# A change to a kernel

A Trainium2 kernel in raw Bass for eight cores. Each change is traced through the code before it is run; then its result is given, and at the end why.

## The inputs

From the reference program:

~~~python
kernel_name = 'mk_perceiver_d1_seqx_r2_bfb7d6'
~~~

The reference program's inputs, by name, type and shape, before any split over the cores:

~~~text
x: float32 [16, 64, 512]
ctx_768: float32 [16, 512, 384]
L0_xattn_Wq: float32 [512, 512]
L0_xattn_bq: float32 [512]
L0_xattn_Wk: float32 [384, 512]
L0_xattn_bk: float32 [512]
L0_xattn_Wv: float32 [384, 512]
L0_xattn_bv: float32 [512]
L0_xattn_Wo: float32 [512, 512]
L0_xattn_bo: float32 [512]
L0_attn_w_qkv: float32 [512, 3072]
L0_attn_w_out: float32 [1024, 512]
L0_attn_b_out: float32 [512]
L0_attn_ln_gamma: float32 [512]
L0_attn_ln_beta: float32 [512]
L0_ffn_W_fc: float32 [2048, 512]
L0_ffn_b_fc: float32 [2048]
L0_ffn_A_fc: float32 [16, 512]
L0_ffn_B_fc: float32 [2048, 16]
L0_ffn_W_proj: float32 [512, 2048]
L0_ffn_b_proj: float32 [512]
L0_ffn_A_proj: float32 [16, 2048]
L0_ffn_B_proj: float32 [512, 16]
~~~

## The kernel

This version passes the check below. Parts that the changes do not touch are left out, as marked.

~~~python
from contextlib import ExitStack
import numpy as np
import concourse.bass as bass
from concourse import mybir
from concourse.alu_op_type import AluOpType as ALU
ACT = mybir.ActivationFunctionType
F32 = mybir.dt.float32
F32R = mybir.dt.float32r
I32 = mybir.dt.int32
X, XY = mybir.AxisListType.X, mybir.AxisListType.XY
CORES = 8
P = 128
DMA = 16
BANK = 512
SBUF_FROM, SBUF_TO = 16512, 229144
B, Q, S, D, C = 2, 64, 512, 512, 384
TOK = B * Q
DC, CC, SC = D // P, C // P, S // P
HEADS, LHEADS, DH = 16, 32, 32
PAIRS = HEADS // 2
INNER = LHEADS * DH
G = INNER // P
F = 2048
FT = F // P
R = 16
LR = 32
SCALE = DH ** -0.5
CLAMP = 10000.0
REST = 1792
RESTS = 14
RING = 6
VW = DH + 1
NANS = B * PAIRS + RESTS // 2
QMAX = 127.0
MAGIC = 1.5 * 2.0 ** 23
LORA = 2.0
NORM_EPS = (1e-5, 1e-5, 1e-6, 1e-5)
PIECES = (4, 5, 0, 1, 2, 3)
class Arena:
    def __init__(self, nc, at, to):
        self.nc, self.at, self.to = nc, at, to
    def place(self, name, shape, dtype=F32):
        size = 4 * int(np.prod(shape[1:]))
        t = self.nc.alloc_sbuf_tensor_at(name, shape, dtype, offset=self.at)
        self.last = self.at
        self.at += -(-size // 32) * 32
        assert self.at <= self.to, (name, self.at, self.to)
        return t
    def over(self, name, shape, dtype):
        return self.nc.alloc_sbuf_tensor_at(name, shape, dtype, offset=self.last)
def perceiver(nc, a, out):
    with ExitStack() as st:
        def sem(name):
            return st.enter_context(nc.semaphore(name))
        pairs = [st.enter_context(nc.psum_tensor(f"banks{i}", [P, 2, BANK], F32)) for i in range(4)]
        keep = Arena(nc, SBUF_FROM, SBUF_TO)
        place = keep.place
        resid = place("resid", [P, D])
        ident = place("ident", [P, P])
        ones = place("ones", [P, P])
        xn = place("xn", [P, D])
# ... lines 62 to 64 left out
        bout_row, bo_row, gamma_row, beta_row = (row_biases[LR * i:LR * i + 1, :] for i in range(4))
# ... lines 66 to 69 left out
        stats, moments, rstd = place("stats", [P, 2, 6]), place("moments", [P, 2]), place("rstd", [P, 1])
# ... lines 71 to 143 left out
        lscore_banks = (pairs[0], pairs[3])
        norm_banks = (O_ps[1], T_ps[0])
        y_banks, y2_banks = (O_ps[0], T_ps[1]), (U[0], U[1])
        wk_loaded, ctx0_loaded = [sem(f"wk_loaded{i}") for i in range(3)], [sem(f"ctx0_loaded{c}") for c in range(CC)]
        ctx1_loaded, wv_loaded, x_loaded, wq_loaded, wo_loaded = (sem(n) for n in ("ctx1_loaded", "wv_loaded", "x_loaded", "wq_loaded", "wo_loaded"))
        cols_loaded, rows_loaded, rows_copied = sem("cols_loaded"), sem("rows_loaded"), sem("rows_copied")
        rest_loaded, rest_seen = [sem(f"rest_loaded{i}") for i in range(RING)], sem("rest_seen")
        wqkv_loaded, wout_loaded = [sem(f"wqkv_loaded{i}") for i in range(6)], sem("wout_loaded")
        wfc_loaded, wpj_loaded = [sem(f"wfc_loaded{i}") for i in range(4)], [sem(f"wpj_loaded{i}") for i in range(4)]
        lora_loaded, bfc_loaded, bpj_loaded, stored = sem("lora_loaded"), sem("bfc_loaded"), sem("bpj_loaded"), sem("stored")
        ident_ready, ones_set, consts_set = sem("ident_ready"), sem("ones_set"), sem("consts_set")
        wk_high, wk_low, ctx_high, ctx_low, wv_high, wv_low = (sem(n) for n in ("wk_high", "wk_low", "ctx_high", "ctx_low", "wv_high", "wv_low"))
        mean_ready = sem("mean_ready")
        half_seen, moments_ready, eps_added, rstd_ready, xn_ready, xn_turned, xnT_ready = sem("half_seen"), sem("moments_ready"), sem("eps_added"), sem("rstd_ready"), sem("xn_ready"), sem("xn_turned"), sem("xnT_ready")
        q_ready, bq_scaled, q_biased, q_is_high, q_spread = sem("q_ready"), sem("bq_scaled"), sem("q_biased"), sem("q_is_high"), sem("q_spread")
        unit_ready, k_high, k_low, v_ready = sem("unit_ready"), sem("k_high"), sem("k_low"), sem("v_ready")
        scores_ready, rawmax_ready, max_ready, exp_done, clamped = (sem(n) for n in ("scores_ready", "rawmax_ready", "max_ready", "exp_done", "clamped"))
        turned, pv_ready, sum_inverted, out_taken = (sem(n) for n in ("turned", "pv_ready", "sum_inverted", "out_taken"))
        probs_copied = sem("probs_copied")
        nan_step, nan_summed = sem("nan_step"), sem("nan_summed")
        uniform_summed, uniform_copied, uniform_turned, uniform_ready, outs_turned, at_biased, at_ready = (sem(n) for n in ("uniform_summed", "uniform_copied", "uniform_turned", "uniform_ready", "outs_turned", "at_biased", "at_ready"))
        y_ready, x_ready, beta_added, rows_spread = sem("y_ready"), sem("x_ready"), sem("beta_added"), sem("rows_spread")
        piece_ready, piece_copied, lvals_zeroed, lvals_ready = (sem(n) for n in ("piece_ready", "piece_copied", "lvals_zeroed", "lvals_ready"))
        lscores_ready, lmax_ready, shifted, lexp_done = (sem(n) for n in ("lscores_ready", "lmax_ready", "shifted", "lexp_done"))
        lsum_ready, lsum_inverted, lnormed, lturned, lturned_copied, lpv_ready, louts_ready = (sem(n) for n in ("lsum_ready", "lsum_inverted", "lnormed", "lturned", "lturned_copied", "lpv_ready", "louts_ready"))
        y2_ready, y2_step = sem("y2_ready"), sem("y2_step")
        part_seen, wmax_ready, max_spread, allmax_turned, allmax_ready, scale_step = (sem(n) for n in ("part_seen", "wmax_ready", "max_spread", "allmax_turned", "allmax_ready", "scale_step"))
        fc_rounded, fc_ready, pj_ready = sem("fc_rounded"), sem("fc_ready"), sem("pj_ready")
        fc_last_ready, pj_rounded = sem("fc_last_ready"), sem("pj_rounded")
        a_high, a_low, bfc_high, bpj_high, bfc_low, bpj_low = (sem(n) for n in ("a_high", "a_low", "bfc_high", "bpj_high", "bfc_low", "bpj_low"))
        u_ready, u_step, u_packed, u_summed = (sem(n) for n in ("u_ready", "u_step", "u_packed", "u_summed"))
        xT_is_high, xT_is_low = sem("xT_is_high"), sem("xT_is_low")
        h_ready, gelu_done, h_turned, h_is_high, h_is_low = (sem(n) for n in ("h_ready", "gelu_done", "h_turned", "h_is_high", "h_is_low"))
        hscale_ready, unscale_ready, unscale_turned = sem("hscale_ready"), sem("unscale_ready"), sem("unscale_turned")
        halves_set, half_out, z_ready, o_ready = sem("halves_set"), sem("half_out"), sem("z_ready"), sem("o_ready")
        block = st.enter_context(nc.Block())
        UNITS = [(kind, 0, u) for kind in ("keys", "values") for u in range(DC)]
        UNITS += [("values", 1, 0), ("keys", 1, 0), ("values", 1, 1), ("values", 1, 2), ("keys", 1, 1), ("values", 1, 3), ("keys", 1, 2), ("keys", 1, 3)]
        BESIDE = {0: 6, 1: 7, 3: 8, 4: 9, 5: 10, 6: 11, 7: 12, 8: 13, 9: 14, 11: 15}
        SEEN_BESIDE = {0: 0, 1: 2, 3: 4, 5: 6, 6: 8, 8: 10, 10: 12}
        SPLIT_BESIDE = {1: (0,), 2: (1, 2)}
        WK_PARTS = slice(0, P), slice(P, 2 * P), slice(2 * P, D)
        def own(e):
            return slice(64 * e, 64 * e + 64)
        def unit_bank(w):
            return (U + S_ps)[w] if w < DC else U[w % 2]
        def used_up(w):
            kind, b, u = UNITS[w]
            return (k_low, 2 * (4 * b + u + 1)) if kind == "keys" else (v_ready, 4 * b + u + 1)
        def seen(i):
            return rest_seen, i // 2 + 1
        def buffer(i):
            return rest[(i + 2) % RING]
        def output_half(i):
            return slice((1 - i) * D // 2, (2 - i) * D // 2)
        def by_chunk(ap):
            return ap.rearrange("p (c n) -> p c n", c=4)
        def turned_norm(half):
            return norm_banks[half][:, 0:2 * P].rearrange("p (c n) -> p c n", c=2)
        def latent_values(k, b, e):
            to = lvals[b][64 * e:64 * e + 64, 8 * k:8 * k + 8, e, :]
            return to, S_ps[k][64 * b:64 * b + 64, :].rearrange("p (j e d) -> p j e d", j=8, e=2)[:, :, e, :]
        def all_maxima(w):
            return (S_ps[1], S_ps[0])[w][:, 0:P]
        def octet(o):
            return lprobs[:, 4 * (o // 2):4 * (o // 2) + 4, 2 * (o % 2):2 * (o % 2) + 2, :]
        def queries(r):
            return qT[32 * r:32 * r + 32].rearrange("p c (b q) -> p c b q", b=B)
        def placed_queries(t, r, at_rows):
            by_half = t[32 * at_rows:32 * at_rows + 32].rearrange("p (c i) b n -> p c i b n", i=2)
            return by_half[:, :, r // 2, :, (r % 2) * Q:(r % 2 + 1) * Q]
        def high_queries(r, at_rows):
            return placed_queries(q_high, r, at_rows)
        def low_queries(r):
            return placed_queries(q_low, r, r)
        @block.sync
        def _(sp):
# ... lines 221 to 223 left out
            sp.dma_start(wk_raw[:, :, WK_PARTS[1]], a["wk"][:, :, WK_PARTS[1]]).then_inc(wk_loaded[1], DMA)
            sp.dma_start(resid[:], a["x"]).then_inc(x_loaded, DMA)
            sp.dma_start(wk_raw[:, :, WK_PARTS[2]], a["wk"][:, :, WK_PARTS[2]]).then_inc(wk_loaded[2], DMA)
            sp.dma_start(col_biases[:], a["col_biases"]).then_inc(cols_loaded, DMA)
            sp.dma_start(wq[:], a["wq"]).then_inc(wq_loaded, DMA)
            sp.dma_start(wv_raw[:], a["wv"]).then_inc(wv_loaded, DMA)
            sp.dma_start(ctx_raw[1][:], a["ctx"][:, 1]).then_inc(ctx1_loaded, DMA)
            sp.dma_start(row_biases[0:P:LR, :], a["rows"]).then_inc(rows_loaded, DMA)
            for i in range(RESTS):
                if i >= RING:
# ... lines 234 to 254 left out
            for i in range(2):
                sp.wait_ge(o_ready, i + 1)
                cols = output_half(i)
                sp.dma_start(out[:, cols], o_rows[:, cols]).then_inc(stored, DMA)
            sp.wait_ge(stored, 2 * DMA)
        @block.gpsimd
        def _(pool):
            pool.memset(ident[:], 0.0).then_inc(ident_ready, 1)
            pool.wait_ge(ident_ready, 1)
            pool.affine_select(out=ident[:], in_=ident[:], compare_op=ALU.not_equal, fill=1.0, base=0,
                               pattern=[[-1, P]], channel_multiplier=1).then_inc(ident_ready, 1)
            pool.memset(q_high[:].bitcast(F32), 0.0).then_inc(consts_set, 1)
            pool.memset(q_low[:].bitcast(F32), 0.0).then_inc(consts_set, 1)
            pool.memset(power[:], -0.5).then_inc(consts_set, 1)
            pool.memset(lowest[:], -CLAMP).then_inc(consts_set, 1)
            for b in range(B):
                pool.memset(vals[b][:, :, :, DH:VW], 1.0).then_inc(consts_set, 1)
            pool.wait_ge(consts_set, 6)
            def invert_deviation(k):
                pool.wait_ge(eps_added, k + 1)
                pool.tensor_tensor(rstd[:], variance[:], power[:], ALU.pow).then_inc(rstd_ready, 1)
            invert_deviation(0)
            invert_deviation(1)
            pool.wait_ge(xn_ready, 4)
            pool.wait_ge(pv_ready, B * PAIRS)
            for b in range(B):
                pool.memset(lvals[b][:], 0.0).then_inc(lvals_zeroed, 1)
            pool.wait_ge(rows_copied, 2)
            pool.tensor_tensor(resid[:], resid[:], beta_rows[:], ALU.add).then_inc(beta_added, 1)
            def lnormalise(o):
                pool.wait_ge(lsum_inverted, o + 1)
                pool.tensor_tensor(octet(o), octet(o), rowsum[o % 2][:].unsqueeze(3).to_broadcast((P, 4, 2, Q)), ALU.mult).then_inc(lnormed, 1)
            def fc_whole(i):
                pool.wait_ge(fc_rounded, 2 * i + 2)
                pool.tensor_scalar(wfc[:, i, :], wfc_raw[:, i, :], -MAGIC, 1.0, ALU.add, ALU.mult).then_inc(fc_ready, 1)
            lnormalise(0)
            lnormalise(1)
            fc_whole(0)
            lnormalise(2)
            lnormalise(3)
            fc_whole(1)
            fc_whole(2)
            invert_deviation(2)
            invert_deviation(3)
            pool.wait_ge(rstd_ready, 4)
            pool.wait_ge(bpj_high, 1)
            rows = slice(2 * LR, 3 * LR)
            pool.tensor_tensor(b_pj[rows], bpj_raw[rows], b_pj[rows].bitcast(F32), ALU.subtract).then_inc(bpj_low, 1)
        @block.scalar
        def _(act):
            def unit(w):
                kind, b, u = UNITS[w]
                act.wait_ge(unit_ready, w + 1)
                if kind == "keys":
                    for e in range(2):
                        act.activation(keys[b][own(e), 2 * u + e, :], unit_bank(w)[own(e), :], ACT.Identity, bias=bk[own(e), u:u + 1]).then_inc(k_high, 1)
                else:
                    act.copy(vals[b][:, u, :, 0:DH], unit_bank(w)[:].rearrange("p (h d) -> p h d", h=HEADS)).then_inc(v_ready, 1)
            def take_norm(k):
                for half in range(2):
                    act.wait_ge(xn_turned, 2 * k + half + 1)
                    act.copy(xnT[:, 2 * half:2 * half + 2, :], turned_norm(half)).then_inc(xnT_ready, 1)
            def exponentials(n):
                act.wait_ge(max_ready, n + 1)
                if n >= 2:
                    act.wait_ge(turned, n - 1)
                act.activation(bounds[n % 2][:], lowest[:], ACT.Exp, bias=negmax[n % 2][:])
                act.activation(probs[n % 2][:], S_ps[n % 2][:], ACT.Exp, bias=negmax[n % 2][:],
                               accum_out=nansum[:, n:n + 1]).then_inc(exp_done, 1)
            def high_keys_weights(part):
                act.wait_ge(wk_loaded[part], DMA)
                act.copy(wkh[:, :, WK_PARTS[part]], wk_raw[:, :, WK_PARTS[part]]).then_inc(wk_high, 1)
            high_keys_weights(0)
            for c in range(CC):
# ... lines 329 to 337 left out
            act.wait_ge(wv_loaded, DMA)
            act.copy(wvh[:], wv_raw[:]).then_inc(wv_high, 1)
            act.wait_ge(q_ready, 1)
            act.wait_ge(bq_scaled, 1)
# ... lines 342 to 345 left out
            for r in range(4):
                act.copy(high_queries(r, r), queries(r)).then_inc(q_is_high, 1)
                if r == 1:
                    unit(3)
            unit(4)
            def copy_turned(n):
                act.wait_ge(turned, n + 1)
                if n >= 2:
                    act.wait_ge(pv_ready, n - 1)
                act.copy(probsT[n % 2][:], T_ps[n % 2][:]).then_inc(probs_copied, 1)
            def high_context(c):
                act.activation(cth[1][:, c, :], ctx_raw[1][:, c, :], ACT.Copy, accum_out=ctxsum[:, c, 1:2]).then_inc(ctx_high, 1)
            unit(5)
            act.wait_ge(ctx1_loaded, DMA)
            for n in range(B * PAIRS):
                exponentials(n)
                if n >= 1:
                    copy_turned(n - 1)
                if n in BESIDE:
                    unit(BESIDE[n])
                for c in SPLIT_BESIDE.get(n, ()):
                    high_context(c)
            copy_turned(B * PAIRS - 1)
            act.wait_ge(rows_spread, 1)
            act.copy(gamma_rows[:], U[0][:]).then_inc(rows_copied, 1)
            take_norm(1)
            act.wait_ge(rows_spread, 2)
            act.copy(beta_rows[:], U[1][:]).then_inc(rows_copied, 1)
            def piece(k):
                act.wait_ge(piece_ready, k + 1)
                i = (0, 2, 1, 3)[k]
                act.copy(qkT[:, 4 * i:4 * i + 4, :], by_chunk((S_ps + T_ps)[k][:])).then_inc(piece_copied, 1)
            def values(k):
                act.wait_ge(piece_ready, 5 + k)
                act.wait_ge(lvals_zeroed, B)
                for b, e in ((0, 0), (0, 1), (1, 0), (1, 1)):
                    to, bank = latent_values(k, b, e)
                    act.copy(to, bank).then_inc(lvals_ready, 1)
            def lexp(o):
                act.wait_ge(shifted, o + 1)
                heads = octet(o).rearrange("p g r k -> p g (r k)")
                act.activation(heads, heads, ACT.Exp, scale=SCALE).then_inc(lexp_done, 1)
            def copy_lturned(o):
                act.wait_ge(lturned, o + 1)
                act.copy(lprobsT[:, 4 * o:4 * o + 4, :], by_chunk(T_ps[o % 2][:])).then_inc(lturned_copied, 1)
            def take_louts(half):
                act.wait_ge(lpv_ready, half + 1)
                act.copy(louts[:, 4 * half:4 * half + 4, :], by_chunk(S_ps[half][:])).then_inc(louts_ready, 1)
            def fc_round(i, halves=(0, 1)):
                cols = slice(halves[0] * F // 2, (halves[-1] + 1) * F // 2)
                act.activation(wfc_raw[:, i, cols], wfc_raw[:, i, cols], ACT.Copy, scale=winv[:, 0:1], bias=MAGIC).then_inc(fc_rounded, len(halves))
            def pj_round(i):
                act.activation(wpj_raw[:, 4 * i:4 * i + 4, 0:D], wpj_raw[:, 4 * i:4 * i + 4, 0:D], ACT.Copy, scale=winv[:, 1:2], bias=MAGIC).then_inc(pj_rounded, 1)
# ... lines 399 to 415 left out
            act.wait_ge(lora_loaded, DMA)
            act.copy(aT[:, :, 0:R], aT_raw[:, 0:DC]).then_inc(a_high, 1)
            act.copy(wpj[:, :, D:D + R], aT_raw[:, DC:]).then_inc(a_high, 1)
            copy_lturned(2)
            copy_lturned(3)
# ... lines 421 to 424 left out
            for half in range(2):
                act.copy(b_fc[:, half * F // 2:(half + 1) * F // 2], bfc_raw[:, half * F // 2:(half + 1) * F // 2]).then_inc(bfc_high, 1)
            act.wait_ge(bpj_loaded, DMA)
            act.copy(b_pj[:], bpj_raw[:]).then_inc(bpj_high, 1)
            act.wait_ge(scale_step, 6)
            pj_round(0)
            pj_round(1)
            for half in range(2):
                act.wait_ge(xn_turned, 4 + half + 1)
                act.copy(xT_high[:, 2 * half:2 * half + 2, :], turned_norm(half)).then_inc(xT_is_high, 1)
            pj_round(2)
            pj_round(3)
            act.activation(no_use[:], ident[:, 0:1], ACT.Gelu)
            def gelu(k):
                act.wait_ge(h_ready, k + 1)
                act.activation(h_rows[:, k * BANK:(k + 1) * BANK], (U + S_ps)[k][:], ACT.Gelu, scale=hscale[:]).then_inc(gelu_done, 1)
            def high(k):
                act.wait_ge(h_turned, k + 1)
                act.copy(h_high[:, 4 * k:4 * k + 4, :], by_chunk((T_ps + U)[k][:])).then_inc(h_is_high, 1)
            act.wait_ge(hscale_ready, 1)
            gelu(0)
# ... lines 446 to 453 left out
        def _(dve):
            def half_statistics(src, half):
                dve.bn_stats(stats[:, half, :], src).then_inc(half_seen, 1)
            def moments_of_halves(k):
                dve.wait_ge(half_seen, 2 * k + 2)
                dve.bn_aggr(moments[:], stats[:]).then_inc(moments_ready, 1)
                dve.wait_ge(moments_ready, k + 1)
                dve.tensor_scalar(variance[:], moments[:, 1:2], NORM_EPS[k], None, ALU.add).then_inc(eps_added, 1)
            def normalise():
                for half in range(2):
                    cols = slice(half * D // 2, (half + 1) * D // 2)
                    dve.tensor_scalar(xn[:, cols], resid[:, cols], moments[:, 0:1], rstd[:], ALU.subtract, ALU.mult).then_inc(xn_ready, 1)
            def low(dst, raw, high, done):
                dve.tensor_tensor(dst, raw, high.bitcast(F32), ALU.subtract).then_inc(done, 1)
            def unit(w):
                kind, b, u = UNITS[w]
                if kind == "keys":
                    dve.wait_ge(k_high, 2 * (4 * b + u + 1))
                    for e in range(2):
                        dve.scalar_tensor_tensor(keys[b][own(1 - e), 2 * u + e, :], unit_bank(w)[own(e), :], bk[own(e), u:u + 1],
                                                 keys[b][own(e), 2 * u + e, :].bitcast(F32), ALU.add, ALU.subtract).then_inc(k_low, 1)
            def see_rest(i):
                first, second = buffer(i), buffer(i + 1)
                for n in (i, i + 1):
                    dve.wait_ge(rest_loaded[(n + 2) % RING], (n // RING + 1) * DMA)
                at_k = B * PAIRS + i // 2
                dve.scalar_tensor_tensor(first[:], first[:], 0.0, second[:], ALU.mult, ALU.mult, accum_out=nansum[:, at_k:at_k + 1]).then_inc(rest_seen, 1)
            dve.memset(ones[:], 1.0).then_inc(ones_set, 1)
            def low_keys_weights(part):
                dve.wait_ge(wk_high, part + 1)
                low(wkl[:, :, WK_PARTS[part]], wk_raw[:, :, WK_PARTS[part]], wkh[:, :, WK_PARTS[part]], wk_low)
# ... lines 485 to 496 left out
            dve.wait_ge(cols_loaded, DMA)
            dve.tensor_scalar(bqs[:], bq, SCALE, None, ALU.mult).then_inc(bq_scaled, 1)
            unit(0)
            unit(1)
# ... lines 501 to 503 left out
            for r in range(4):
                dve.wait_ge(q_is_high, r + 1)
                dve.tensor_tensor(low_queries(r), queries(r), high_queries(r, r).bitcast(F32), ALU.subtract).then_inc(q_spread, 1)
                dve.tensor_copy(high_queries(r, r ^ 2), high_queries(r, r).bitcast(F32)).then_inc(q_spread, 1)
                if r == 1:
                    unit(3)
            def maximum(n):
                dve.wait_ge(scores_ready, n + 1)
                dve.tensor_reduce(rawmax[n % 2][:], S_ps[n % 2][:], X, ALU.max, negate=True).then_inc(rawmax_ready, 1)
                dve.wait_ge(rawmax_ready, n + 1)
                if n >= 2:
                    dve.wait_ge(exp_done, n - 1)
                dve.tensor_scalar(negmax[n % 2][:], rawmax[n % 2][:], CLAMP, -CLAMP, ALU.min, ALU.max).then_inc(max_ready, 1)
            def clamp(n):
                dve.wait_ge(exp_done, n + 1)
                dve.tensor_scalar(probs[n % 2][:], probs[n % 2][:], 1.0, bounds[n % 2][:], ALU.min, ALU.max).then_inc(clamped, 1)
            def take_outputs(g):
                b, half = g // 2, g % 2
                dve.wait_ge(pv_ready, 4 * g + 4)
                o = O_ps[g % 2][:, 0:4 * VW].rearrange("p (j d) -> p j d", j=4)
                dve.reciprocal(rsum[:], o[:, :, DH]).then_inc(sum_inverted, 1)
                dve.wait_ge(sum_inverted, g + 1)
                dst = outs[:, b, half * P:(half + 1) * P].rearrange("p (h e) -> p h e", h=4)
                dve.tensor_tensor(dst, o[:, :, 0:DH], rsum[:].unsqueeze(2).to_broadcast((P, 4, DH)), ALU.mult).then_inc(out_taken, 1)
            def bias_outputs(g):
                b, half = g // 2, g % 2
                chunks = slice(2 * half, 2 * half + 2)
                dve.wait_ge(outs_turned, g + 1)
                dve.tensor_tensor(at[:, chunks, b, :], U[b][:, half * P:(half + 1) * P].rearrange("p (k q) -> p k q", k=2),
                                  bv[:, chunks].unsqueeze(2).to_broadcast((P, 2, Q)), ALU.add).then_inc(at_biased, 1)
            def choose(chunks, batches):
                shape = (P, chunks.stop - chunks.start, batches.stop - batches.start, Q)
                dve.copy_predicated(at[:, chunks, batches], T_ps[0][:, 0:1].bitcast(I32).unsqueeze(1).unsqueeze(2).to_broadcast(shape),
                                    uniform[:, chunks, batches].unsqueeze(3).to_broadcast(shape)).then_inc(at_ready, 1)
            N = B * PAIRS
            maximum(0)
            for n in range(N):
# ... lines 541 to 550 left out
                if n == 2:
                    dve.tensor_scalar(ctxmean[:], ctxsum[:], 1.0 / S, None, ALU.mult).then_inc(mean_ready, 1)
                    dve.wait_ge(mean_ready, 1)
                    dve.tensor_copy(mean_parts[:, :, 0, :], ctxmean[:]).then_inc(mean_ready, 1)
                    dve.wait_ge(mean_ready, 2)
                    low(mean_parts[:, :, 1, :], ctxmean[:], mean_parts[:, :, 0, :], mean_ready)
                    dve.wait_ge(ident_ready, 2)
                    dve.tensor_tensor(both_parts[:], ident[0:2 * B, 0:B], ident[0:2 * B, B:2 * B], ALU.add).then_inc(mean_ready, 1)
                if n % 4 == 2 and n > 4:
                    take_outputs(n // 4 - 1)
# ... lines 561 to 563 left out
                if n == 5:
                    dve.wait_ge(uniform_turned, 1)
                    dve.tensor_tensor(uniform[:], O_ps[1][:, 0:DC * B].rearrange("p (k b) -> p k b", k=DC), bv.unsqueeze(2).to_broadcast((P, DC, B)), ALU.add).then_inc(uniform_ready, 1)
                if n == 14:
                    bias_outputs(0)
                    bias_outputs(1)
            dve.wait_ge(exp_done, N)
            dve.wait_ge(rest_seen, RESTS // 2)
            dve.tensor_tensor(isnan[:], nansum[:], nansum[:], ALU.not_equal).then_inc(nan_step, 1)
            dve.wait_ge(nan_step, 1)
            dve.tensor_reduce(anynan[:], isnan[:], X, ALU.max).then_inc(nan_step, 1)
            bias_outputs(2)
            dve.wait_ge(nan_summed, 1)
            dve.wait_ge(uniform_ready, 1)
            dve.wait_ge(at_biased, 3)
            choose(slice(0, 2), slice(0, 2))
            choose(slice(2, 4), slice(0, 1))
            take_outputs(3)
            bias_outputs(3)
            dve.wait_ge(at_biased, 4)
            choose(slice(2, 4), slice(1, 2))
            for half in range(2):
                cols = slice(half * D // 2, (half + 1) * D // 2)
                dve.wait_ge(y_ready, half + 1)
                dve.tensor_tensor(resid[:, cols], y_banks[half][:, 0:D // 2], resid[:, cols], ALU.add).then_inc(x_ready, 1)
                dve.wait_ge(x_ready, half + 1)
                half_statistics(resid[:, cols], half)
            moments_of_halves(1)
            dve.wait_ge(rstd_ready, 2)
            normalise()
            def lmaximum(o):
                dve.wait_ge(lscores_ready, o + 1)
                s = lscore_banks[o % 2].rearrange("p r (g k) -> p r g k", g=G)[:, :, 4 * (o // 2):4 * (o // 2) + 4, :]
                dve.tensor_reduce(rowmax[o % 2][:], s, X, ALU.max).then_inc(lmax_ready, 1)
                dve.wait_ge(lmax_ready, o + 1)
                dve.tensor_tensor(octet(o).rearrange("p g r k -> p r g k"), s, rowmax[o % 2][:].unsqueeze(3).to_broadcast((P, 2, 4, Q)), ALU.subtract).then_inc(shifted, 1)
            def lsum(o):
                dve.wait_ge(lexp_done, o + 1)
                if o >= 2:
                    dve.wait_ge(lnormed, o - 1)
                dve.tensor_reduce(rowsum[o % 2][:], octet(o), X, ALU.add).then_inc(lsum_ready, 1)
                dve.wait_ge(lsum_ready, o + 1)
                dve.reciprocal(rowsum[o % 2][:], rowsum[o % 2][:]).then_inc(lsum_inverted, 1)
            def part_max(w, i, raw, loaded, axes=X):
                dve.wait_ge(loaded, DMA)
                dve.tensor_reduce(absmax[:, w, i:i + 1], raw, axes, ALU.max, apply_absolute_value=True).then_inc(part_seen, 1)
            def fc_part(i):
                part_max(0, i, wfc_raw[:, i, :], wfc_loaded[i])
            def fc_last_whole():
                dve.wait_ge(fc_rounded, 8)
                dve.tensor_scalar(wfc[:, 3, :], wfc_raw[:, 3, :], MAGIC, None, ALU.subtract).then_inc(fc_last_ready, 1)
            def pj_whole(i):
                dve.wait_ge(pj_rounded, i + 1)
                dve.tensor_scalar(wpj[:, 4 * i:4 * i + 4, 0:D], wpj_raw[:, 4 * i:4 * i + 4, 0:D], MAGIC, None, ALU.subtract).then_inc(pj_ready, 1)
            def pj_part(i):
                part_max(1, i, wpj_raw[:, 4 * i:4 * i + 4, 0:D], wpj_loaded[i], XY)
            def whole_max(w):
                dve.wait_ge(part_seen, 4 * w + 4)
                dve.tensor_reduce(wmax[:, w:w + 1], absmax[:, w, :], X, ALU.max).then_inc(wmax_ready, 1)
                dve.wait_ge(wmax_ready, w + 1)
                dve.tensor_scalar(spread_max[:], ident[:], wmax[:, w:w + 1], None, ALU.mult).then_inc(max_spread, 1)
            def scales(w):
                dve.wait_ge(allmax_turned, w + 1)
                dve.tensor_reduce(allmax[:, w:w + 1], all_maxima(w), X, ALU.max).then_inc(allmax_ready, 1)
                dve.wait_ge(allmax_ready, w + 1)
                dve.tensor_scalar(wscale[:, w:w + 1], allmax[:, w:w + 1], 1.0 / QMAX, None, ALU.mult).then_inc(scale_step, 1)
                dve.wait_ge(scale_step, 3 * w + 1)
                dve.reciprocal(winv[:, w:w + 1], wscale[:, w:w + 1]).then_inc(scale_step, 1)
                dve.wait_ge(scale_step, 3 * w + 2)
                dve.tensor_scalar(wtwice[:, w:w + 1], winv[:, w:w + 1], LORA, None, ALU.mult).then_inc(scale_step, 1)
            def low_rows(k):
                dve.wait_ge(bfc_high, k + 1)
                rows, cols = slice(2 * LR, 3 * LR), slice(k * F // 2, (k + 1) * F // 2)
                low(b_fc[rows, cols], bfc_raw[rows, cols], b_fc[rows, cols], bfc_low)
            for i in range(4):
                fc_part(i)
# ... lines 640 to 648 left out
            lsum(3)
            for i in range(3):
                pj_part(i)
            dve.wait_ge(a_high, 2)
            low(aT[:, :, R:2 * R], aT_raw[:, 0:DC], aT[:, :, 0:R], a_low)
            low(wpj[:, :, D + R:D + 2 * R], aT_raw[:, DC:], wpj[:, :, D:D + R], a_low)
            pj_part(3)
            whole_max(1)
            scales(1)
            for half in range(2):
                dve.wait_ge(y2_ready, half + 1)
                half_statistics(y2_banks[half][:, 0:D // 2], half)
            moments_of_halves(2)
            dve.wait_ge(rows_copied, 1)
            for half in range(2):
                cols = slice(half * D // 2, (half + 1) * D // 2)
                dve.scalar_tensor_tensor(y_rows[:, cols], y2_banks[half][:, 0:D // 2], moments[:, 0:1], gamma_rows[:, cols], ALU.subtract, ALU.mult).then_inc(y2_step, 1)
            dve.wait_ge(y2_step, 2)
            dve.wait_ge(rstd_ready, 3)
            dve.wait_ge(beta_added, 1)
            dve.scalar_tensor_tensor(resid[:], y_rows[:], rstd[:], resid[:], ALU.mult, ALU.add).then_inc(x_ready, 1)
            dve.wait_ge(x_ready, 3)
            for half in range(2):
                half_statistics(resid[:, half * D // 2:(half + 1) * D // 2], half)
            moments_of_halves(3)
            for half in range(2):
                cols = slice(half * D // 2, (half + 1) * D // 2)
                dve.tensor_scalar(xn[:, cols], resid[:, cols], moments[:, 0:1], None, ALU.subtract).then_inc(xn_ready, 1)
            fc_last_whole()
            for half in range(2):
                dve.wait_ge(xT_is_high, half + 1)
                low(xT_low[:, 2 * half:2 * half + 2, :], turned_norm(half), xT_high[:, 2 * half:2 * half + 2, :], xT_is_low)
            dve.wait_ge(rstd_ready, 4)
            dve.tensor_scalar(hscale[:], rstd[:], wscale[:, 0:1], None, ALU.mult).then_inc(hscale_ready, 1)
            dve.tensor_scalar(unscale[:], variance[:].to_broadcast((P, LR)), rstd[:], winv[:, 0:1], ALU.mult, ALU.mult).then_inc(unscale_ready, 1)
            def pack(w, u, bank, rows):
                dve.wait_ge(u_ready, w + 1)
                dve.wait_ge(u_step, 3 * w + 1)
                dve.tensor_scalar(u_raw[0:rows, :], bank[0:rows, 0:TOK], wtwice[0:rows, w:w + 1], None, ALU.mult).then_inc(u_step, 1)
                dve.wait_ge(u_step, 3 * w + 2)
                dve.tensor_copy(u[0:LR, :], u_raw[:]).then_inc(u_step, 1)
                dve.tensor_copy(u[2 * LR:3 * LR, :], u_raw[:]).then_inc(u_packed, 1)
                dve.wait_ge(u_step, 3 * w + 3)
                low(u[LR:2 * LR, :], u_raw[:], u[0:LR, :], u_packed)
            low_rows(0)
            dve.wait_ge(unscale_turned, 1)
            dve.tensor_copy(u_raw[:], T_ps[1][0:LR, 0:TOK]).then_inc(u_step, 1)
            dve.memset(u_rows[:, R:LR], 1.0 / LORA).then_inc(halves_set, 1)
            pack(0, u_fc, O_ps[0], R)
            low_rows(1)
# ... lines 699 to 707 left out
            dve.wait_ge(u_packed, 2)
            dve.tensor_reduce(u_rows[:, 0:R], O_ps[0][:, D // 2:D // 2 + 2 * R].rearrange("p (i r) -> p r i", i=2), X, ALU.add).then_inc(u_step, 1)
            dve.wait_ge(bpj_low, 1)
            dve.scalar_tensor_tensor(o_rows[:, output_half(0)], O_ps[0][:, 0:D // 2], wscale[:, 1:2], resid[:, output_half(0)], ALU.mult, ALU.add).then_inc(half_out, 1)
            pack(1, u_pj, S_ps[0], LR)
            dve.wait_ge(half_out, 1)
            for i in range(2):
                cols = output_half(i)
                dve.wait_ge(z_ready, i + 1)
                dve.scalar_tensor_tensor(o_rows[:, cols], (S_ps[1], O_ps[1])[i][:, 0:D // 2], wscale[:, 1:2], (o_rows, resid)[i][:, cols], ALU.mult, ALU.add).then_inc(o_ready, 1)
        @block.tensor
        def _(pe):
            def unit(w):
                kind, b, u = UNITS[w]
                if w >= DC:
                    pe.wait_ge(*used_up(w - (DC if w < DC + 2 else 2)))
                cols = slice(u * P, (u + 1) * P)
                if kind == "keys":
                    ops = [(l[:, c, cols], r[:, c, :]) for c in range(CC) for l, r in ((wkh, cth[b]), (wkl, cth[b]), (wkh, ctl[b]))]
# ... lines 727 to 739 left out
            def turn_norm(k):
                for half in range(2):
                    pe.wait_ge(xn_ready, 2 * k + half + 1)
                    for c in range(2):
                        at_c = (2 * half + c) * P
                        mm = pe.transpose(norm_banks[half][:, c * P:(c + 1) * P], xn[:, at_c:at_c + P], ident[:])
                    mm.then_inc(xn_turned, 1)
            def keep_warm(times, bank=S_ps[1]):
                for _ in range(times):
                    pe.matmul(bank[:, 0:P], ones[:], ones[:], start=True, stop=True)
# ... lines 750 to 764 left out
            def scores(n):
                b, j = n // PAIRS, n % PAIRS
                if n < 2:
                    pe.wait_ge(q_spread, 4 * (n + 1))
                    pe.wait_ge(*used_up(n + 2))
                pe.wait_ge(k_low, 2 * (4 * b + j // 2 + 1))
                if n >= 2:
                    pe.wait_ge(exp_done, n - 1)
                pe.matmul(S_ps[n % 2][:], q_high[:, j, b, :], keys[b][:, j, :], start=True, stop=False)
                pe.matmul(S_ps[n % 2][:], q_low[:, j, b, :], keys[b][:, j, :], start=False, stop=True).then_inc(scores_ready, 1)
            def turn_probs(n):
                pe.wait_ge(clamped, n + 1)
                if n >= 2:
                    pe.wait_ge(probs_copied, n - 1)
                for c in range(SC):
                    mm = pe.transpose(T_ps[n % 2][:, c * P:(c + 1) * P], probs[n % 2][:, c * P:(c + 1) * P], ident[:])
                mm.then_inc(turned, 1)
# ... lines 782 to 795 left out
            def turn_outputs(g):
                b, half = g // 2, g % 2
                pe.wait_ge(out_taken, g + 1)
                pe.transpose(U[b][:, half * P:(half + 1) * P], outs[:, b, half * P:(half + 1) * P], ident[:]).then_inc(outs_turned, 1)
            def uniform_values(c):
                pe.wait_ge(mean_ready, 4)
                for wv in (wvh, wvl):
                    mm = pe.matmul(O_ps[1][0:2 * B, :], mean_parts[:, c].rearrange("p i b -> p (i b)"), wv[:, c, :], start=(c == 0 and wv is wvh), stop=(c == CC - 1 and wv is wvl))
                if c == CC - 1:
                    mm.then_inc(uniform_summed, 1)
            def turn_uniform():
                pe.wait_ge(uniform_copied, 1)
                for k in range(DC):
                    mm = pe.matmul(O_ps[1][:, k * B:(k + 1) * B], uniform_rows[:, k * P:(k + 1) * P], both_parts[:], start=True, stop=True)
                mm.then_inc(uniform_turned, 1)
            def project_attention(half, chunks):
                for k in chunks:
                    mm = pe.matmul(y_banks[half][:, 0:D // 2], at[:, k].rearrange("p b q -> p (b q)"), wo[:, k, half * D // 2:(half + 1) * D // 2], start=False, stop=(k == DC - 1))
                    if k == DC - 1:
                        mm.then_inc(y_ready, 1)
            N = B * PAIRS
            scores(0)
            unit(5)
            for n in range(N):
                if n + 1 < N:
                    scores(n + 1)
                if n in BESIDE:
                    unit(BESIDE[n])
                if n >= 13:
                    pe.wait_ge(*used_up(len(UNITS) - 1))
                    keep_warm(1, U[1])
                if n >= 1:
                    turn_probs(n - 1)
                if n >= 2:
                    weighted_values(n - 2)
                if n == 3:
                    for c in range(CC):
                        uniform_values(c)
                if n == 4:
                    turn_uniform()
                if n == 13:
                    pe.wait_ge(*used_up(len(UNITS) - 2))
                    turn_outputs(0)
                    turn_outputs(1)
            def add_bias(half):
                pe.matmul(y_banks[half][:, 0:D // 2], ones[LR:LR + 1, :], bo_row[:, half * D // 2:(half + 1) * D // 2], start=True, stop=False)
            turn_outputs(2)
            keep_warm(2, S_ps[0])
            turn_probs(N - 1)
            weighted_values(N - 2)
            pe.wait_ge(rows_loaded, DMA)
            add_bias(0)
            pe.wait_ge(nan_step, 2)
            pe.matmul(T_ps[0][:, 0:1], ones[:], anynan[:], start=True, stop=True).then_inc(nan_summed, 1)
            weighted_values(N - 1)
            add_bias(1)
            pe.wait_ge(wo_loaded, DMA)
            pe.wait_ge(at_ready, 2)
            project_attention(0, range(0, 2))
            turn_outputs(3)
            project_attention(1, range(0, 2))
            pe.wait_ge(at_ready, 3)
            project_attention(0, range(2, 4))
            project_attention(1, range(2, 4))
            for i, row in enumerate((gamma_row, beta_row)):
                pe.matmul(U[i][:], ones[LR * (2 + i):LR * (2 + i) + 1, :], row, start=True, stop=True).then_inc(rows_spread, 1)
            keep_warm(4)
            turn_norm(1)
            keep_warm(2)
            def piece(k):
                pe.wait_ge(wqkv_loaded[PIECES[k]], DMA)
                for m in range(4):
                    for c in range(DC):
                        if k == 0 and m == 0 and c % 2 == 0:
                            pe.wait_ge(xnT_ready, 2 + c // 2 + 1)
                        mm = pe.matmul((S_ps + T_ps)[k][:, m * P:(m + 1) * P], wqkv[:, PIECES[k], c, m * P:(m + 1) * P], xnT[:, c, :], start=(c == 0), stop=(c == DC - 1))
                    if m == 3:
                        mm.then_inc(piece_ready, 1)
            def values(k, beside=None):
                pe.wait_ge(wqkv_loaded[PIECES[4 + k]], DMA)
                pe.wait_ge(piece_copied, k + 1)
                for c in range(DC):
                    mm = pe.matmul(S_ps[k][:], xnT[:, c, :], wqkv[:, PIECES[4 + k], c, :], start=(c == 0), stop=(c == DC - 1))
                    if c == DC - 1:
                        mm.then_inc(piece_ready, 1)
                    if beside is not None and c == 1:
                        lscores(beside)
            def lscores(half):
                pe.wait_ge(piece_copied, 2 * half + 2)
                if not half:
                    pe.wait_ge(rows_copied, 2)
                if half:
                    pe.wait_ge(shifted, 2)
                    pe.wait_ge(allmax_ready, 1)
                for pair in range(2):
                    for g in range(4 * half, 4 * half + 4):
                        for i in range(2):
                            rows = slice(32 * (2 * pair + i), 32 * (2 * pair + i) + 32)
                            for b in range(B):
                                toks = slice(b * Q, (b + 1) * Q)
                                mm = pe.matmul(lscore_banks[pair][64 * b:64 * b + 64, i, g * Q:(g + 1) * Q], qkT[rows, g, toks], qkT[rows, G + g, toks], start=True, stop=True)
                    mm.then_inc(lscores_ready, 1)
            def turn_maxima(w):
                pe.wait_ge(max_spread, w + 1)
                pe.matmul(all_maxima(w), ones[:], spread_max[:], start=True, stop=True).then_inc(allmax_turned, 1)
            def turn_lprobs(o):
                pe.wait_ge(lnormed, o + 1)
                if o >= 2:
                    pe.wait_ge(lturned_copied, o - 1)
                for i in range(4):
                    mm = pe.transpose(T_ps[o % 2][:, i * P:(i + 1) * P], octet(o)[:, i].rearrange("p r k -> p (r k)"), ident[:])
                mm.then_inc(lturned, 1)
            def lweighted(k):
                pe.wait_ge(lturned_copied, 2 * k + 2)
                pe.wait_ge(lvals_ready, 4 * k + 4)
                for i in range(4):
                    for b in range(B):
                        for o in (2 * k, 2 * k + 1):
                            pair = (4 * (4 * k + i) + 2 * (o % 2)) // 2
                            dst = S_ps[k][64 * (o % 2):64 * (o % 2) + 64, i * TOK + b * Q:i * TOK + (b + 1) * Q]
                            mm = pe.matmul(dst, lvals[b][:, pair].rearrange("p e d -> p (e d)"), lprobsT[:, 4 * o + i, b * Q:(b + 1) * Q], start=True, stop=True)
                mm.then_inc(lpv_ready, 1)
            def project_latents(chunks, halves=(0, 1)):
                for half in halves:
                    cols = slice(half * D // 2, (half + 1) * D // 2)
                    for g in chunks:
                        if g == 0:
# ... lines 923 to 954 left out
            def hidden(k):
                for n, part, in_parts in ((0, xT_high, xT_is_high), (1, xT_low, xT_is_low)):
                    for c in range(DC):
                        if k == 2 and c == 0 and n == 0:
                            pe.wait_ge(allmax_ready, 2)
                        if k == 0 and c < 3:
                            pe.wait_ge(fc_ready, c + 1)
                        if k == 0 and c == 3:
                            pe.wait_ge(fc_last_ready, 1)
                        if k == 0:
                            pe.wait_ge(in_parts, c // 2 + 1)
                        pe.matmul((U + S_ps)[k][:], part[:, c, :], wfc[:, c, k * BANK:(k + 1) * BANK], start=(c == 0 and n == 0), stop=False)
            def add_lora(k):
                if k == 0:
                    pe.wait_ge(u_packed, 2)
                pe.wait_ge(bfc_low, k // 2 + 1)
                pe.matmul((U + S_ps)[k][:], u_fc[:], b_fc[:, k * BANK:(k + 1) * BANK], start=False, stop=True).then_inc(h_ready, 1)
            def turn_hidden(k):
                pe.wait_ge(gelu_done, k + 1)
                for i in range(4):
                    f = 4 * k + i
                    mm = pe.transpose((T_ps + U)[k][:, i * P:(i + 1) * P], h_rows[:, f * P:(f + 1) * P], ident[:])
                mm.then_inc(h_turned, 1)
            def project(k, half, chunks=range(4)):
                cols = slice(D // 2, D + 2 * R) if half == 0 else slice(0, D // 2)
                pe.wait_ge(pj_ready, k + 1)
                pe.wait_ge(h_is_low, k + 1)
                for f in (4 * k + i for i in chunks):
                    for n, part in enumerate((h_high, h_low)):
                        mm = pe.matmul(O_ps[half][:, 0:cols.stop - cols.start], part[:, f, :], wpj[:, f, cols], start=(f == 0 and n == 0), stop=(half == 0 and f == FT - 1 and n == 1))
                if half == 0 and f == FT - 1:
                    mm.then_inc(u_summed, 1)
            def output_lora(half):
                bank = (S_ps[1], O_ps[1])[half]
                pe.matmul(bank[:, 0:D // 2], u_pj[:], b_pj[:, output_half(half)], start=(half == 0), stop=True).then_inc(z_ready, 1)
            hidden(0)
            pe.wait_ge(unscale_ready, 1)
            pe.transpose(T_ps[1][0:LR, 0:TOK], unscale[:], ident[:]).then_inc(unscale_turned, 1)
            pe.wait_ge(a_low, 2)
            parts = [(aT[:, c, 0:R], x[:, c, :]) for x in (xT_high, xT_low) for c in range(DC)] + [(aT[:, c, R:2 * R], xT_high[:, c, :]) for c in range(DC)]
# ... lines 995 to 1015 left out
            pe.wait_ge(halves_set, 1)
            pe.transpose(S_ps[0][0:LR, 0:TOK], u_rows[:], ident[:]).then_inc(u_ready, 1)
            project(2, 1)
            project(3, 1, range(2))
# ... lines 1020 to 1024 left out
SHAPES = {
# ... lines 1026 to 1030 left out
def chunks(w):
    return np.ascontiguousarray(w.reshape(-1, P, w.shape[1]).transpose(1, 0, 2))
def by_pair_group(v):
    return v.reshape(2, 4, 2, DH, *v.shape[1:]).swapaxes(1, 2).reshape(v.shape)
def pieces(w):
    blocks = w.reshape(DC, P, 6, BANK).transpose(1, 2, 0, 3)
    placed = np.empty_like(blocks)
    placed[:, list(PIECES)] = blocks[:, [0, 2, 1, 3, 4, 5]]
    return np.ascontiguousarray(placed)
def three_times(rows):
    padded = np.zeros((3, LR, rows.shape[1]), rows.dtype)
    padded[:, :len(rows)] = rows
    return padded.reshape(3 * LR, -1)
def columns(v):
    return v.reshape(DC, P).T
def kernel(x, ctx_768, L0_xattn_Wq, L0_xattn_bq, L0_xattn_Wk, L0_xattn_bk, L0_xattn_Wv, L0_xattn_bv, L0_xattn_Wo, L0_xattn_bo,
# ... lines 1047 to 1064 left out
    for core in range(CORES):
# ... lines 1066 to 1074 left out
    args = {name: nc.dram_tensor(f"{name}_dram", shape, F32, kind="ExternalInput").ap() for name, shape in SHAPES.items()}
    out = nc.dram_tensor("out_dram", (P, D), F32, kind="ExternalOutput").ap()
# ... lines 1077 to 1080 left out
~~~

## The check

Each version is built for the chip and then run in the instruction-level simulator with its race detector on. The run must end, and the outputs must be finite and agree with the reference within bounds. A version can fail by a data race, a semaphore race, a deadlock, NaN or inf, wrong values, a read of memory that it has not written, or a refusal by the build. The simulator fills memory that was never written with NaN and refuses most reads of bytes that still belong to an earlier tile.

## Change 1, to the kernel above

~~~diff
--- before.py
+++ after.py
@@ -162,7 +162,7 @@
         probs_copied = sem("probs_copied")
         nan_step, nan_summed = sem("nan_step"), sem("nan_summed")
         uniform_summed, uniform_copied, uniform_turned, uniform_ready, outs_turned, at_biased, at_ready = (sem(n) for n in ("uniform_summed", "uniform_copied", "uniform_turned", "uniform_ready", "outs_turned", "at_biased", "at_ready"))
-        y_ready, x_ready, beta_added, rows_spread = sem("y_ready"), sem("x_ready"), sem("beta_added"), sem("rows_spread")
+        y_ready, resid_copied, x_ready, beta_added, rows_spread = sem("y_ready"), sem("resid_copied"), sem("x_ready"), sem("beta_added"), sem("rows_spread")
         piece_ready, piece_copied, lvals_zeroed, lvals_ready = (sem(n) for n in ("piece_ready", "piece_copied", "lvals_zeroed", "lvals_ready"))
         lscores_ready, lmax_ready, shifted, lexp_done = (sem(n) for n in ("lscores_ready", "lmax_ready", "shifted", "lexp_done"))
         lsum_ready, lsum_inverted, lnormed, lturned, lturned_copied, lpv_ready, louts_ready = (sem(n) for n in ("lsum_ready", "lsum_inverted", "lnormed", "lturned", "lturned_copied", "lpv_ready", "louts_ready"))
@@ -280,6 +280,7 @@
             for b in range(B):
                 pool.memset(lvals[b][:], 0.0).then_inc(lvals_zeroed, 1)
             pool.wait_ge(rows_copied, 2)
+            pool.wait_ge(resid_copied, 2)
             pool.tensor_tensor(resid[:], resid[:], beta_rows[:], ALU.add).then_inc(beta_added, 1)
             def lnormalise(o):
                 pool.wait_ge(lsum_inverted, o + 1)
@@ -366,6 +367,9 @@
                 for c in SPLIT_BESIDE.get(n, ()):
                     high_context(c)
             copy_turned(B * PAIRS - 1)
+            for half in range(2):
+                act.wait_ge(y_ready, half + 1)
+                act.copy(resid[:, half * D // 2:(half + 1) * D // 2], y_banks[half][:, 0:D // 2]).then_inc(resid_copied, 1)
             act.wait_ge(rows_spread, 1)
             act.copy(gamma_rows[:], U[0][:]).then_inc(rows_copied, 1)
             take_norm(1)
@@ -583,14 +587,12 @@
             dve.wait_ge(at_biased, 4)
             choose(slice(2, 4), slice(1, 2))
             for half in range(2):
-                cols = slice(half * D // 2, (half + 1) * D // 2)
                 dve.wait_ge(y_ready, half + 1)
-                dve.tensor_tensor(resid[:, cols], y_banks[half][:, 0:D // 2], resid[:, cols], ALU.add).then_inc(x_ready, 1)
-                dve.wait_ge(x_ready, half + 1)
-                half_statistics(resid[:, cols], half)
+                half_statistics(y_banks[half][:, 0:D // 2], half)
             moments_of_halves(1)
             dve.wait_ge(rstd_ready, 2)
-            normalise()
+            for half in range(2):
+                dve.tensor_scalar(xn[:, half * D // 2:(half + 1) * D // 2], y_banks[half][:, 0:D // 2], moments[:, 0:1], rstd[:], ALU.subtract, ALU.mult).then_inc(xn_ready, 1)
             def lmaximum(o):
                 dve.wait_ge(lscores_ready, o + 1)
                 s = lscore_banks[o % 2].rearrange("p r (g k) -> p r g k", g=G)[:, :, 4 * (o // 2):4 * (o // 2) + 4, :]
@@ -667,7 +669,7 @@
             dve.wait_ge(rstd_ready, 3)
             dve.wait_ge(beta_added, 1)
             dve.scalar_tensor_tensor(resid[:], y_rows[:], rstd[:], resid[:], ALU.mult, ALU.add).then_inc(x_ready, 1)
-            dve.wait_ge(x_ready, 3)
+            dve.wait_ge(x_ready, 1)
             for half in range(2):
                 half_statistics(resid[:, half * D // 2:(half + 1) * D // 2], half)
             moments_of_halves(3)
@@ -838,7 +840,9 @@
                     turn_outputs(0)
                     turn_outputs(1)
             def add_bias(half):
-                pe.matmul(y_banks[half][:, 0:D // 2], ones[LR:LR + 1, :], bo_row[:, half * D // 2:(half + 1) * D // 2], start=True, stop=False)
+                cols = slice(half * D // 2, (half + 1) * D // 2)
+                pe.matmul(y_banks[half][:, 0:D // 2], ones[LR:LR + 1, :], bo_row[:, cols], start=True, stop=False)
+                pe.matmul(y_banks[half][:, 0:D // 2], ident[:], resid[:, cols], start=False, stop=False)
             turn_outputs(2)
             keep_warm(2, S_ps[0])
             turn_probs(N - 1)
@@ -863,6 +867,8 @@
             turn_norm(1)
             keep_warm(2)
             def piece(k):
+                if k == 2:
+                    pe.wait_ge(resid_copied, 2)
                 pe.wait_ge(wqkv_loaded[PIECES[k]], DMA)
                 for m in range(4):
                     for c in range(DC):
~~~

### Trace

1. Hunks in order.
   - Semaphore `resid_copied` is added beside `y_ready`, `x_ready`.
   - Pool: `pool.wait_ge(resid_copied, 2)` goes before the beta add into `resid`.
   - Scalar: after `copy_turned(15)`, two copies from `y_banks[half][:, 0:256]` into halves of `resid`, each after `y_ready` half+1.
   - Vector: the add into `resid` and its `x_ready` wait go; `half_statistics` and the `xn` tensor_scalar now read `y_banks` (`O_ps[0]`, `T_ps[1]`).
   - Vector: the later `x_ready` wait falls from 3 to 1.
   - Tensor: `add_bias` gains `matmul(..., ident[:], resid[:, cols], start=False, stop=False)`.
   - Tensor: `piece(2)` waits for `resid_copied` 2.

2. Is the sum still right? A matmul gives lhsT.T @ rhs, and `ident` is the 128×128 identity, so the new matmul adds `resid[:, cols]` unchanged. `add_bias(half)` opens the group with `start=True` over 256 columns; the identity matmul and `project_attention` follow with `start=False`, closing at k = 3 with `stop=True`. The bank therefore holds bias + x + projection, which is what the removed DVE add produced. Operands are F32 in SBUF, the output is 256 fp32 of one bank: legal.

3. Are `ident` and `resid` written before PE reads them? `resid` arrives by `x_loaded`; its earlier readers on DVE produced `xn` for norm 0, and PE's `turn_norm` waits on `xn_ready`, so the load lies before through that chain. The `x_loaded` wait line itself is among those left out. `ident` already serves PE's transposes in `turn_probs`. Nothing writes `resid` between the load and the new ACT copies.

4. Could ACT overwrite `resid` while PE still reads it? The copy of half 0 writes columns 0–255 after `y_ready` 1, which is carried by the k = 3 matmul of half 0. The identity matmul of half 0 was earlier on PE, and the Trainium skill states that matmuls start and complete in program order. The identity matmul of half 1 reads columns 256–511, and ACT writes those only after `y_ready` 2. This pair is ordered.

5. Counts. `x_ready` formerly got two increments from the halves and one from the latent residual; two are gone, and `wait_ge(x_ready, 1)` matches the one left. `half_seen` still gets two per norm, so `moments_of_halves(1)` at 4 is met. `xn_ready` still gets two in the new loop, so `turn_norm(1)` (3, 4) and Pool's `xn_ready` 4 are met. `resid_copied` reaches 2.

6. Can the new waits form a cycle? ACT waits for `y_ready` 1 and 2 before `rows_spread`. PE raises `y_ready` from `at_ready` 2 and 3, which DVE raises after `nan_summed`, `take_outputs(3)` and `bias_outputs(3)`. Those need `pv_ready` 16 and `copy_turned(15)`, which precedes the new ACT waits. PE's `piece(2)` then waits for ACT copies that need nothing later from PE. Pool's wait follows `rows_copied` 2, later on ACT than the copies. No cycle is found.

7. Are the banks reused too early? `T_ps[1]`, y bank 1, is next written by `piece(3)`, after the `piece(2)` wait at 2 and after `turn_norm(1)` waited for `xn_ready` 4, so both the ACT copies and the DVE normalisation are finished. `O_ps[0]` is not a norm bank; `turn_norm(1)` writes `O_ps[1]` and `T_ps[0]`. `lscores` may reach `pairs[3]`, whose mapping to the names is left out, but it waits for `piece_copied` 2 or 4, which ACT raises after its two copies into `resid`; `values` use `piece_ready` counts 5 and up, so they come after `piece(2)`. Writes after reads hold.

8. Later use of `resid`: Pool adds beta after `resid_copied` 2 and raises `beta_added`; DVE waits for `beta_added` 1 before the latent residual. That chain carries ACT's write to DVE, closing the removed DVE ownership.

9. Operands of the new DVE reads. `bn_stats` from PSUM is already used on `y2_banks`. The tensor_scalar has one PSUM tensor and two [P,1] SBUF scalars; the skill's limit is one PSUM tensor input, with pointer scalars not counted. `moments` is covered by the `moments_ready` wait and `rstd` by `rstd_ready` 2.

10. Now the two readers of the y banks against each other. ACT: `act.wait_ge(y_ready, half + 1)` then a copy reading `y_banks[half][:, 0:256]`. DVE: `dve.wait_ge(y_ready, half + 1)` then `half_statistics(y_banks[half][:, 0:D // 2], half)`. Half 0: both are released by `y_ready` = 1 and read `O_ps[0]`, all four quadrants. Half 1: both are released by `y_ready` = 2 and read `T_ps[1]`. Does any line order them? DVE waits for `half_seen`, `moments_ready`, `rstd_ready`, never `resid_copied`. ACT waits only for `y_ready`. Nothing does, and the later DVE normalisation of the same banks is equally free of `resid_copied`.

11. Is read against read harmless? By bytes yes, since neither writes. The Trainium skill's PSUM page, however, says that two different engines on one bank and quadrant at once raise `PSUM_COLLISION`, and that ScalarE-read with VectorE-read was measured to do so on every execute, with wrong data returned. It asks for guarding by bank and quadrant rather than by address.

12. Does the kernel elsewhere treat the bank as the unit? In `lscores(1)` PE writes columns from g = 4, disjoint from those DVE reads for octets 0 and 1, and still waits for `shifted` 2. Where ACT and DVE both read a bank, as in `xT_high` and `xT_low`, DVE waits for `xT_is_high` first. The keys units likewise wait for `k_high`. In the printed lines the changed y banks are the one place where both engines read a bank without such a wait.

13. Weighing. Values, counts, reuse of banks and freedom from deadlock all close. The unordered ACT and DVE reads of `O_ps[0]` and `T_ps[1]` do not: both engines leave the same semaphore value together, so an overlap is close to certain on any schedule where ACT has drained by then. The remaining doubt is whether the detector counts a pair of reads as a bank conflict; if not, this version passes. The forecast is a PSUM bank conflict, met first at `y_ready` 1 on `O_ps[0]`.

Verdict before the run: it fails with a data race (chance of passing: 40 in 100).

### Result

The version failed with a data race.

~~~text
PsumBankConflict: PSUM bank conflict (core 0): Activation READ(banks3) and the earlier DVE READ(banks3) both use PSUM bank 6, partitions 0-31, and nothing orders them: the earlier instruction is DVE instruction #121 and engine Activation is only synchronized with DVE instructions through #120.
Prior Instruction I-804 : DVE BNStats wait:S[y_ready]>=1 out=[dt.float32@stats_60_set:[[12, 128], [1, 6]]] in=[dt.float32@banks3_set:[[1024, 128], [1, 256]]]  update:S[half_seen]++1
Current Instruction I-462 : ACT TensorCopy wait:S[y_ready]>=1 out=[dt.float32@resid_49_set:[[512, 128], [1, 256]]] in=[dt.float32@banks3_set:[[1024, 128], [1, 256]]]  update:S[resid_copied]++1
~~~

## Trying a fix

Step 10 found this fault. DVE BNStats, instruction #121, and the Activation copy into `resid` both wait only for `y_ready` 1 and read bank 6, `O_ps[0]`. Activation is synchronized with DVE through #120. `resid_copied` must hold DVE, covering `T_ps[1]` and normalisation too.

~~~diff
--- before.py
+++ after.py
@@ -588,5 +588,5 @@
             choose(slice(2, 4), slice(1, 2))
             for half in range(2):
-                dve.wait_ge(y_ready, half + 1)
+                dve.wait_ge(resid_copied, half + 1)
                 half_statistics(y_banks[half][:, 0:D // 2], half)
             moments_of_halves(1)
~~~

Each statistic now follows the ACT copy of its bank, and that copy follows `y_ready`, so the PE write stays ordered before DVE. Normalisation follows both copies. The second `resid_copied` increment follows the first on ACT, so the first wait is safe. ACT needs nothing later from DVE before the copies, hence no cycle. The remaining risk is a fault at a left-out line, such as the `x_loaded` wait; it weighs little. Chance of passing: 91 in 100.

The patched version passed the check.

The run confirms that the one replaced wait clears the check; the patched version was not run on a chip. The patch cures the fault, since each DVE statistic and the later normalisation follow the ACT copies. It gives up the overlap of a half's copy with its statistics, and keeps the rest of the change. Making ACT wait for `xn_ready` 4 before its copies is another place to mend, not tested.

## Why change 1 failed

Two engines on one PSUM bank and quadrant must be ordered, reads against reads included. The rule comes from the message and from the PSUM page of the Trainium skill. A wait by each reader on the same producer count does not supply that order.

In the starting kernel only DVE read the y sums in these banks: it added them into `resid`, and the statistics read `resid`.

A run on a chip would be harmed if the reads overlap: the page measured ScalarE-read with VectorE-read as `PSUM_COLLISION` on 20/20 executes, with colliding readers mostly getting wrong data. This pair on a chip is not run.

The trace in hindsight. Step 10 decided it, by asking which line orders the two readers of the y banks; step 11 supplied the rule from the PSUM page. Both hold. The failing result settles the doubt left in step 13: the detector does count a pair of reads as a bank conflict. The pass of the patched version bears this out, and no second fault showed.

Step 3 rested partly on the left-out `x_loaded` wait and the left-out norm 0 calls. Step 7 rested on the left-out mapping of `pairs[3]` and on the left-out order of the `piece`, `values` and `lscores` calls.

To carry over. When a change makes a second engine read a PSUM bank, in a quadrant of 32 partitions that another engine already reads there, check that a semaphore orders the two reads; a wait on the same producer count releases both together and orders nothing between them.
